# Layer 1 edge pass: destination indices spread over partitions by a matmul against a row of ones, and the Vector engine's setup before its opening semaphore credits

A Trainium2 kernel in raw Bass, reviewed for correctness before it was run.

## The reference

~~~python
import numpy as np
import jax
import jax.numpy as jnp
def _softmax(x, axis=-1):
    return jax.nn.softmax(x, axis=axis)
def _gelu(x):
    return jax.nn.gelu(x, approximate=True)
def _silu(x):
    return jax.nn.silu(x)
def _sigmoid(x):
    return jax.nn.sigmoid(x)
def _layernorm(x, axis=-1, eps=1e-05):
    m = jnp.mean(x, axis=axis, keepdims=True)
    v = jnp.var(x, axis=axis, keepdims=True)
    return (x - m) / jnp.sqrt(v + eps)
def _scatter_add(tgt, idx, src, axis=0):
    return tgt.at[idx].add(src)
def _segment_sum(src, seg, n):
    return jax.ops.segment_sum(src, seg, n)
kernel_name = 'mk_gnn_resnorm_d2_gnn_r8_3ecc0a'
def setup_inputs(seed: int=0):
    np.random.seed(seed)
    _w = jnp.asarray
    def _rec_inputs():
        import jax
        import jax.numpy as jnp
        _gk = jax.random.key(seed)
        x = -0.000202 + 1 * jax.random.normal(jax.random.fold_in(_gk, 1), (6250, 128), jnp.float32)
        _s = jax.random.randint(jax.random.fold_in(_gk, 2), (100000,), 0, 6250, jnp.int32)
        _d = jax.random.randint(jax.random.fold_in(_gk, 3), (100000,), 0, 6250, jnp.int32)
        _loop = jnp.arange(6250, dtype=jnp.int32)
        src = jnp.concatenate([_s, _d, _loop])
        dst = jnp.concatenate([_d, _s, _loop])
        _o = jnp.argsort(dst, stable=True)
        src = src[_o]
        dst = dst[_o]
        edge_attr_128 = -4.21973e-05 + 0.999841 * jax.random.normal(jax.random.fold_in(_gk, 11), (206250, 128), jnp.float32)
        edge_attr_16 = 0.000196303 + 1.00016 * jax.random.normal(jax.random.fold_in(_gk, 12), (206250, 16), jnp.float32)
        edge_weight1 = jax.random.uniform(jax.random.fold_in(_gk, 14), (206250, 1), jnp.float32, 0.0, 0.999999)
        return (x, src, dst, edge_attr_128, edge_attr_16, edge_weight1)
    x, src, dst, edge_attr_128, edge_attr_16, edge_weight1 = _rec_inputs()
    def _L0_gnn_setup():
        import jax, jax.numpy as jnp
        import numpy as np
        H, C = (4, 32)
        NEG_SLOPE = 0.2
        LN_EPS = 1e-05
        N_NODES = 6250
        N_EDGES = 200000
        IN_CH = 128
        EDGE_DIM = 16
        key = jax.random.key(seed)
        ks = jax.random.split(key, 10)
        sc = 0.1
        return {'x': jax.random.normal(ks[0], (N_NODES, IN_CH), jnp.float32), 'edge_index': jax.random.randint(ks[1], (2, N_EDGES), 0, N_NODES, jnp.int32), 'edge_attr': jax.random.normal(ks[2], (N_EDGES, EDGE_DIM), jnp.float32), 'W_lin': jax.random.normal(ks[3], (H * C, IN_CH), jnp.float32) * sc, 'W_edge': jax.random.normal(ks[4], (H * C, EDGE_DIM), jnp.float32) * sc, 'att_src': jax.random.normal(ks[5], (1, H, C), jnp.float32) * sc, 'att_dst': jax.random.normal(ks[6], (1, H, C), jnp.float32) * sc, 'att_edge': jax.random.normal(ks[7], (1, H, C), jnp.float32) * sc, 'bias': jnp.zeros((H * C,), jnp.float32), 'ln_gamma': jnp.ones((H * C,), jnp.float32), 'ln_beta': jnp.zeros((H * C,), jnp.float32)}
    _L0_gnn_all = _L0_gnn_setup()
    _L0_gnn_in = {k: v for k, v in _L0_gnn_all.items() if k in ('W_lin', 'W_edge', 'att_src', 'att_dst', 'att_edge', 'bias', 'ln_gamma', 'ln_beta')}
    del _L0_gnn_all
    def _L1_gnn_setup():
        import jax, jax.numpy as jnp
        import numpy as np
        N_NODES = 6250
        N_EDGES = 75000
        HIDDEN = 128
        N_HEADS = 8
        HEAD_DIM = HIDDEN // N_HEADS
        key = jax.random.key(seed)
        ks = jax.random.split(key, 7)
        x = jax.random.normal(ks[0], (N_NODES, HIDDEN), dtype=jnp.float32)
        w_ij = jax.random.normal(ks[1], (N_EDGES, HIDDEN), dtype=jnp.float32)
        edge_index = jax.random.randint(ks[2], (2, N_EDGES), 0, N_NODES, dtype=jnp.int64)
        cutoff = jax.random.uniform(ks[3], (N_EDGES, 1), dtype=jnp.float32)
        scale = 1.0 / np.sqrt(HIDDEN)
        Wq = jax.random.normal(ks[4], (HIDDEN, HIDDEN), dtype=jnp.float32) * scale
        Wk = jax.random.normal(ks[5], (HIDDEN, HIDDEN), dtype=jnp.float32) * scale
        Wv = jax.random.normal(ks[6], (HIDDEN, HIDDEN), dtype=jnp.float32) * scale
        return {'x': x, 'w_ij': w_ij, 'edge_index': edge_index, 'cutoff': cutoff, 'Wq': Wq, 'Wk': Wk, 'Wv': Wv}
    _L1_gnn_all = _L1_gnn_setup()
    _L1_gnn_in = {k: v for k, v in _L1_gnn_all.items() if k in ('Wq', 'Wk', 'Wv')}
    del _L1_gnn_all
    return {'x': x, 'src': src, 'dst': dst, 'edge_attr_128': edge_attr_128, 'edge_attr_16': edge_attr_16, 'edge_weight1': edge_weight1, 'L0_gnn_W_lin': _L0_gnn_in['W_lin'], 'L0_gnn_W_edge': _L0_gnn_in['W_edge'], 'L0_gnn_att_src': _L0_gnn_in['att_src'], 'L0_gnn_att_dst': _L0_gnn_in['att_dst'], 'L0_gnn_att_edge': _L0_gnn_in['att_edge'], 'L0_gnn_bias': _L0_gnn_in['bias'], 'L0_gnn_ln_gamma': _L0_gnn_in['ln_gamma'], 'L0_gnn_ln_beta': _L0_gnn_in['ln_beta'], 'L1_gnn_Wq': _L1_gnn_in['Wq'], 'L1_gnn_Wk': _L1_gnn_in['Wk'], 'L1_gnn_Wv': _L1_gnn_in['Wv']}
def reference(x, src, dst, edge_attr_128, edge_attr_16, edge_weight1, L0_gnn_W_lin, L0_gnn_W_edge, L0_gnn_att_src, L0_gnn_att_dst, L0_gnn_att_edge, L0_gnn_bias, L0_gnn_ln_gamma, L0_gnn_ln_beta, L1_gnn_Wq, L1_gnn_Wk, L1_gnn_Wv):
    import jax
    import jax.numpy as jnp
    def _L0_gnn_ref(x, edge_index, edge_attr, W_lin, W_edge, att_src, att_dst, att_edge, bias, ln_gamma, ln_beta):
        import jax, jax.numpy as jnp
        import numpy as np
        H, C = (4, 32)
        NEG_SLOPE = 0.2
        LN_EPS = 1e-05
        N_NODES = 6250
        N_EDGES = 200000
        IN_CH = 128
        EDGE_DIM = 16
        N = x.shape[0]
        src, dst = (edge_index[0], edge_index[1])
        xl = (x @ W_lin.T).reshape(N, H, C)
        ef = (edge_attr @ W_edge.T).reshape(-1, H, C)
        x_j = xl[src]
        x_i = xl[dst]
        alpha = (x_i * att_src).sum(-1) + (x_j * att_dst).sum(-1) + (ef * att_edge).sum(-1)
        alpha = jax.nn.leaky_relu(alpha, NEG_SLOPE)
        amax = jax.ops.segment_max(alpha, dst, num_segments=N)
        e = jnp.exp(alpha - amax[dst])
        denom = jax.ops.segment_sum(e, dst, num_segments=N)
        alpha = e / (denom[dst] + 1e-16)
        msg = x_j * alpha[..., None]
        out = jax.ops.segment_sum(msg, dst, num_segments=N)
        out = out.reshape(N, H * C) + bias
        out = out + x
        mu = out.mean(-1, keepdims=True)
        var = ((out - mu) ** 2).mean(-1, keepdims=True)
        out = (out - mu) / jnp.sqrt(var + LN_EPS) * ln_gamma + ln_beta
        return jax.nn.elu(out)
    def _L1_gnn_ref(x, w_ij, edge_index, cutoff, Wq, Wk, Wv):
        import jax, jax.numpy as jnp
        import numpy as np
        N_NODES = 6250
        N_EDGES = 75000
        HIDDEN = 128
        N_HEADS = 8
        HEAD_DIM = HIDDEN // N_HEADS
        n = x.shape[0]
        q = (x @ Wq.T).reshape(n, N_HEADS, HEAD_DIM)
        k = (x @ Wk.T).reshape(n, N_HEADS, HEAD_DIM)
        v = (x @ Wv.T).reshape(n, N_HEADS, HEAD_DIM)
        src = edge_index[0]
        dst = edge_index[1]
        q_i = q[dst]
        k_j = k[src]
        v_j = v[src]
        w = w_ij.reshape(-1, N_HEADS, HEAD_DIM)
        alpha = jnp.sum(q_i * w * k_j, axis=-1) / jnp.sqrt(jnp.float32(HEAD_DIM))
        alpha = alpha * cutoff
        msgs = alpha[..., None] * v_j
        out = jax.ops.segment_sum(msgs, dst, num_segments=n)
        return out.reshape(n, HIDDEN)
    edge_index = jnp.stack([src, dst])
    x = _layernorm(x + _L0_gnn_ref(x, edge_index, edge_attr_16, L0_gnn_W_lin, L0_gnn_W_edge, L0_gnn_att_src, L0_gnn_att_dst, L0_gnn_att_edge, L0_gnn_bias, L0_gnn_ln_gamma, L0_gnn_ln_beta), axis=-1)
    x = _layernorm(x + _L1_gnn_ref(x, edge_attr_128, edge_index, edge_weight1, L1_gnn_Wq, L1_gnn_Wk, L1_gnn_Wv), axis=-1)
    return x
_drawn_inputs = setup_inputs
def setup_inputs(seed=0):
    import zlib
    import numpy as np
    out = dict(_drawn_inputs(seed))
    spreads = {'L0_gnn_bias': (0.0, 0.1), 'L0_gnn_ln_gamma': (1.0, 0.2), 'L0_gnn_ln_beta': (0.0, 0.1)}
    factors = {}
    for name, (base, spread) in spreads.items():
        noise = np.random.default_rng([zlib.crc32(name.encode()), seed]).standard_normal(out[name].shape)
        drawn = base * np.exp(spread * noise) if base else spread * noise
        out[name] = jnp.asarray(drawn.astype(out[name].dtype))
    for name, factor in factors.items():
        out[name] = (out[name] * factor).astype(out[name].dtype)
    return out
~~~

## The kernel before

This version failed with a data race:

~~~text
RaceCondition: Single-core race (core 0)
READ(ring) without proper synchronization with prior op WRITE(ring) which is DVE instruction #2034, but this READ is only synchronized with DVE instructions through #2032.
Prior Instruction I-12220 : DVE Memset out=[dt.float32@ring_set+852816:[[26112, 1], [1, 126]]] mode=Const constant=1065353216 
Current Instruction I-11808 :  PE Matmult wait:S[onehot1T_made]>=R[PE_tmp_11805] out=[dt.float32@psum_set+2048:[[4096, 126], [1, 512]]] in=[dt.float32@dst_all0_set+32768:[[1024, 1], [1, 512]], dt.float32@ring_set+852816:[[26112, 1], [1, 126]]] start_tensor_calc=True stop_tensor_calc=True tile_size=(32, 128) tile_position=(32, 0) 
~~~

Parts that the change does not touch are left out, as marked.

~~~python
import numpy as np
import concourse.bass as bass
from concourse import mybir
F32 = mybir.dt.float32
BF16 = mybir.dt.bfloat16
I32 = mybir.dt.int32
ALU = mybir.AluOpType
ACT = mybir.ActivationFunctionType
AX = mybir.AxisListType
P = 128
NODES, FEAT = 6250, 128
EDGES = 206250
HEADS0, HEADS1 = 4, 8
EDGE_DIM = 16
GROUP = 8
CHUNK_GROUPS = 12
CHUNK_TILES = GROUP * CHUNK_GROUPS
RUNS = P // HEADS0
RUN = CHUNK_TILES * P // RUNS
RUN_TILES = RUN // P
TILES = -(-EDGES // P)
CHUNKS = -(-TILES // CHUNK_TILES)
# ... lines 23 to 25 left out
LAST_TILES = TILES - (CHUNKS - 1) * CHUNK_TILES
LAST_GROUPS = -(-LAST_TILES // GROUP)
NODE_BLOCKS = -(-(NODES + P) // P)
NODE_ROWS = NODE_BLOCKS * P
MROW = FEAT + HEADS0
XROW = MROW + HEADS0
PARTS = 3
WIN = 42
KWIN = PARTS * WIN
PASS_MUL, PASS_SHIFT = 25, 10
MAX_PASSES = (NODES * PASS_MUL >> PASS_SHIFT) + 1
BATCH = 5
BATCHES = NODE_BLOCKS // BATCH
RING_COLS = 2 * CHUNK_TILES * XROW
LN_EPS = 1e-5
SLOPE = 0.2
NEG = -1e30
# ... lines 43 to 59 left out
def program(nc, xT, xpad, src_idx0, src_tile, dst_tile, dst_row, dst_runs, base_rep, last_rep, base_row,
            ea_turned, ea, ew, w_linT, w_lin, att, w_edge, att_edge, wqkvT, rows, ident, iota, node_of, own_tile, sel, sel_heads, fold,
            out):
    S = nc.alloc_semaphore
    def sb(name, shape, dt=F32):
        return nc.alloc_sbuf_tensor(name, shape, dt).ap()
    x_table = nc.dram_tensor("x_table", [NODE_ROWS, XROW], F32, kind="Internal").ap()
    ai_table = nc.dram_tensor("ai_table", [NODE_ROWS, PARTS, HEADS0], BF16, kind="Internal").ap()
    q_table = nc.dram_tensor("q_table", [NODE_ROWS, PARTS, FEAT], BF16, kind="Internal").ap()
    kv_table = nc.dram_tensor("kv_table", [NODE_ROWS, 2 * FEAT], F32, kind="Internal").ap()
# ... lines 70 to 91 left out
    psum = nc.alloc_psum_tensor("psum", [P, 8 * 512], F32).ap()
# ... lines 93 to 112 left out
    AI = NODE_BLOCKS * HEADS0
# ... lines 114 to 129 left out
    PIECE_PAIRS = 5
    PIECES = NODE_BLOCKS // (2 * PIECE_PAIRS)
    PIECE_NODES = 2 * PIECE_PAIRS * P
    LOADS = ((0, 1), (1, 3), (3, PIECES))
# ... lines 134 to 244 left out
def layer0(nc, S, sb, shared):
    k = shared
    GP = GROUP * P
# ... lines 248 to 255 left out
    ROWS = CHUNK_GROUPS * HEADS0
# ... lines 257 to 313 left out
    HALF = CHUNK_GROUPS // 2
    STEPS = 5
    run_ends = [ahead[:, RUN - 1:RUN], cols[:, 0:1], cols[:, 1:2]]
    with nc.Block() as block:
# ... lines 318 to 347 left out
        def _(pool):
            ALL = 16 * CHUNK_TILES
# ... lines 350 to 364 left out
            PAIRS = CHUNKS // 2 - 1
# ... lines 366 to 664 left out
def between(nc, S, sb, shared):
    k = shared
    B = BATCH * FEAT
    DEN = HEADS0
# ... lines 669 to 942 left out
            first_norm(0, 0)
            with dve.Fori(0, BATCHES // 2 - 1) as i:
                for u in range(2):
                    n = 2 * i + u
                    first_sums(1 - u, n + 1)
                    second_sums(u, n, i)
                    first_norm(1 - u, n + 1)
            first_sums(1, BATCHES - 1)
            second_sums(0, BATCHES - 2, BATCHES // 2 - 1)
            first_norm(1, BATCHES - 1)
            second_sums(1, BATCHES - 1, BATCHES // 2 - 1)
def spread(dve, y, stats, mv, rstd):
    for b in range(BATCH):
        dve.bn_stats(stats[:, b, :], y[:, b, :])
    dve.drain()
    for b in range(BATCH):
        dve.bn_aggr(mv[:, b, :], stats[:, b, :])
    dve.drain()
    return dve.tensor_scalar(rstd, mv[:, :, 1], LN_EPS, None, ALU.add)
def layer1(nc, S, sb, shared):
    k = shared
    GP = GROUP * P
    SLOTS = 4
    cut = [0]
    def part(cols):
        cut[0] += cols
        return k["ring"][:, cut[0] - cols:cut[0]]
    tiles3 = lambda t: t.rearrange("p (t n) -> p t n", t=GROUP)
    kv = [tiles3(part(2 * GP)) for _ in range(SLOTS)]
    w = [tiles3(part(GP)) for _ in range(SLOTS)]
    q_win = [part(FEAT // 2).bitcast(BF16)[0:KWIN, :] for _ in range(SLOTS)]
    prod = tiles3(part(GP))
    iota_pass = k["bank"][0][:, 0:WIN]
    message = [tiles3(part(GP)) for _ in range(2)]
    idx = k["idx1"]
    alpha = k["bank"][0][:, P:P + GROUP * HEADS1]
    edge_w = part(GROUPS1 * GROUP)
    assert cut[0] <= RING_COLS - NODE_ROWS
    GW = GROUP * WIN
    onehot = [tiles3(k["work"][:, u * GW:(u + 1) * GW]) for u in range(SLOTS)]
    onehotT = [k["work"][:, SLOTS * GW + u * GP // 2:SLOTS * GW + (u + 1) * GP // 2].bitcast(BF16)[0:KWIN, :] for u in range(2)]
    dst_row = [k["dst_all"][u][0:1, :] for u in range(2)]
    dst_f = [k["dst_all"][u][32:33, :].bitcast(F32) for u in range(2)]
    dst_ps = k["wide"][0][0:KWIN, :]
    ones = part(KWIN)[32:33, :]
    sum_ps = k["bank"][1][:, 0:WIN]
    q_ps = [k["psum"][:, 2 * 512:4 * 512], k["wide"][1]]
    edge_w_in = S("edge_w_in")
    idx_in = S("idx1_in")
    TURNS = 3
    kv_in = [[S(f"kv_in{i}_{c}") for c in range(TURNS)] for i in range(SLOTS)]
    w_in = [S(f"w1_in{i}") for i in range(SLOTS)]
    q_in = [S(f"q_in{i}") for i in range(SLOTS)]
    kv_ready = S("kv_ready")
    dst_in = [S(f"dst1_in{i}") for i in range(2)]
    dst_copied = S("dst1_copied")
    dst_spread = S("dst1_spread")
    onehotT_made = S("onehot1T_made")
    q_spread = S("q_spread")
    q_used = S("q_used")
    msg_made = S("msg1_made")
    summed = S("summed1")
    added = S("added1")
    pool_gate = S("pool1_gate")
    sp_gate = S("sp1_gate")
    ROUNDS = -(-GROUPS1 // SLOTS)
    LAST_ROUND = GROUPS1 - (ROUNDS - 1) * SLOTS
    assert LAST_ROUND == 2 and ROUNDS > 2
    def counters(eng, name):
        return [counter(eng, f"{name}_{what}1") for what in ("groups", "rounds", "full_rounds")]
    def values(eng, counts):
        groups, rounds, full = (eng.snap(reg) for reg in counts)
        return groups, [rounds if j < LAST_ROUND else full for j in range(SLOTS)]
    def count_round(eng, counts, groups):
        eng.reg_add(counts[0], counts[0], groups)
        eng.reg_add(counts[1], counts[1], 1)
        if groups == SLOTS:
            eng.reg_add(counts[2], counts[2], 1)
    with nc.Block() as block:
        @block.sync
        def _(sp):
            passes = sp.value_load(k["passes_sb"][0:1, 0:1], min_val=1, max_val=MAX_PASSES)
            counts = counters(sp, "sp")
            regs = [sp.alloc_register(f"sp_base1{u}") for u in range(SLOTS)]
            def one_round(i, groups, r):
                n0, _ = values(sp, counts)
                starts = window_starts(sp, regs, k["base_sb"], SLOTS * i, r)
                for j in range(groups):
                    sp.wait_ge(dst_copied, n0 + j + 1)
                    sp.dma_start(dst_row[j % 2], k["dst_row"][0:1, bass.DynSlice((SLOTS * i + j) * GP, GP)])\
                      .then_inc(dst_in[j % 2], 16)
                    sp.wait_ge(msg_made, n0 + j + 1)
                    sp.dma_start(q_win[j], k["q_table"][bass.DynSlice(starts[j], WIN), :, :].rearrange("n s f -> (n s) f"))\
                      .then_inc(q_in[j], 16)
                    sp.dma_start(w[j].rearrange("p t f -> p (t f)"), k["ea"][bass.DynSlice(SLOTS * i + j, 1), :, :]
                                 .rearrange("o p n -> (o p) n")).then_inc(w_in[j], 16)
                count_round(sp, counts, groups)
            sp.dma_start(idx, k["src_tile"]).then_inc(idx_in, 16)
            with sp.Fori(0, passes) as r:
                wait_here(sp, msg_made, values(sp, counts)[0] + SLOTS, sp_gate)
                with sp.Fori(0, ROUNDS - 1) as i:
                    one_round(i, SLOTS, r)
                one_round(ROUNDS - 1, LAST_ROUND, r)
        @block.gpsimd
        def _(pool):
            passes = pool.value_load(k["passes_sb"][0:1, 0:1], min_val=1, max_val=MAX_PASSES)
            counts = counters(pool, "pool")
            LAG = 3
            def one_round(i, r):
                n0 = values(pool, counts)[0]
                groups = SLOTS if i < ROUNDS - 1 else LAST_ROUND
                for j in range(groups):
                    wait_here(pool, msg_made, n0 + j + 1, pool_gate)
                    for t in range(GROUP):
                        tile = (SLOTS * i + j) * GROUP + t
                        pool.indirect_dma_start(kv[j][:, t, :], None, k["kv_table"],
                                                bass.IndirectOffsetOnAxis(idx[:, tile:tile + 1], 0))\
                            .then_inc(kv_in[j][i % TURNS], 16)
                        if t == LAG and j:
                            arrived(i, j - 1, r)
                        elif t == LAG and i:
                            arrived(i - 1, SLOTS - 1, r)
                count_round(pool, counts, groups)
            def arrived(i, j, r):
                in_a_pass = -(-(ROUNDS - (j >= LAST_ROUND) - i % TURNS) // TURNS)
                times = r * in_a_pass + (i // TURNS + 1)
                wait_here(pool, kv_in[j][i % TURNS], times * (16 * GROUP), pool_gate)
                pool.sem_inc(kv_ready, 1)
            pool.wait_ge(idx_in, 16)
            with pool.Fori(0, passes) as r:
                wait_here(pool, msg_made, values(pool, counts)[0] + SLOTS, pool_gate)
                for i in range(ROUNDS):
                    one_round(i, r)
                arrived(ROUNDS - 1, LAST_ROUND - 1, r)
        @block.tensor
        def _(pe):
            passes = pe.value_load(k["passes_sb"][0:1, 0:1], min_val=1, max_val=MAX_PASSES)
            counts = counters(pe, "pe")
            def spread_dst(n, j):
                pe.wait_ge(dst_copied, n + 3)
                pe.wait_ge(onehotT_made, n + 2)
                for half in range(2):
                    last = pe.matmul(dst_ps[:, half * 512:(half + 1) * 512], ones, dst_f[j % 2][:, half * 512:(half + 1) * 512],
                                     start=True, stop=True)
                last.then_inc(dst_spread, 1)
            def spread(n, j, nth):
                pe.wait_ge(onehotT_made, n + 3)
                pe.wait_ge(q_in[j], 16 * (nth + 1))
                pe.wait_ge(q_used, n + 1)
                for t in range(GROUP):
                    last = pe.matmul(q_ps[j % 2][:, t * P:(t + 1) * P], onehotT[j % 2][:, t * P:(t + 1) * P], q_win[j],
                                     start=True, stop=True)
                last.then_inc(q_spread, 1)
            def sums(n, j):
                pe.wait_ge(msg_made, n + SLOTS + 1)
                pe.wait_ge(added, n + 1)
                for t in range(GROUP):
                    last = pe.matmul(sum_ps, message[j % 2][:, t, :], onehot[j][:, t, :],
                                     start=t == 0, stop=t == GROUP - 1)
                last.then_inc(summed, 1)
            def one_round(groups, last=False):
                n0, uses = values(pe, counts)
                for j in range(groups):
                    if groups == SLOTS:
                        ahead = (j + 2) % SLOTS
                        spread(n0 + j + 2, ahead, uses[ahead] if j < 2 else uses[ahead] + 1)
                        if not last or j < LAST_ROUND - 1:
                            spread_dst(n0 + j + 3, j + 3)
                    sums(n0 + j, j)
                count_round(pe, counts, groups)
            with pe.Fori(0, passes) as r:
                n0, uses = values(pe, counts)
                for j in range(2):
                    spread_dst(n0 + j, j)
                    spread(n0 + j, j, uses[j])
                spread_dst(n0 + 2, 2)
                with pe.Fori(0, ROUNDS - 2) as i:
                    one_round(SLOTS)
                one_round(SLOTS, True)
                one_round(LAST_ROUND)
        @block.scalar
        def _(act):
            act.wait_ge(idx_in, 16)
            act.dma_start(edge_w, k["ew"]).then_inc(edge_w_in, 16)
            passes = act.value_load(k["passes_sb"][0:1, 0:1], min_val=1, max_val=MAX_PASSES)
            pair = counter(act, "act_pair1")
            with act.Fori(0, passes) as r:
                with act.Fori(0, GROUPS1 // 2) as i:
                    n = act.snap(pair)
                    for u in range(2):
                        act.wait_ge(dst_in[u], 16 * (n + 1))
                        act.wait_ge(dst_spread, 2 * n + u + 1)
                        act.activation(dst_f[u], dst_row[u], ACT.Copy).then_inc(dst_copied, 1)
                    act.reg_add(pair, pair, 1)
        @block.vector
        def _(dve):
            passes = dve.value_load(k["passes_sb"][0:1, 0:1], min_val=1, max_val=MAX_PASSES)
            counts = counters(dve, "dve")
            regs = [dve.alloc_register(f"dve_base1{u}") for u in range(SLOTS)]
            before = dve.alloc_register("dve_base_before1")
            for credit, n in ((onehotT_made, 2), (dst_copied, 2), (dst_spread, 2), (q_spread, 2), (q_used, 2),
                              (msg_made, SLOTS), (added, 1)):
                dve.sem_inc(credit, n)
            dve.memset(k["sumT"], 0.0)
            dve.memset(ones, 1.0)
            dve.tensor_copy(iota_pass, k["iota_sb"])
            dve.tensor_copy(k["node_pass"], k["node_col"])
            dve.drain()
            dve.wait_ge(edge_w_in, 16)
            def make_onehot(i, n, j):
                dve.wait_ge(dst_spread, n + 3)
                dve.wait_ge(q_spread, n + 1)
                dve.tensor_scalar(onehotT[j % 2], dst_ps, k["base_f"][0:KWIN, bass.DynSlice(i, 1)],
                                  k["node_pass"][0:KWIN, :], ALU.subtract, ALU.is_equal).then_inc(onehotT_made, 1)
                dve.tensor_tensor(out=onehot[j], in0=iota_pass.unsqueeze(1).to_broadcast([P, GROUP, WIN]),
                                  in1=k["drel"][:, bass.DynSlice(i * GROUP, GROUP)].unsqueeze(2)
                                  .to_broadcast([P, GROUP, WIN]), op=ALU.is_equal)
            def messages(i, n, j, nth):
                dve.wait_ge(kv_ready, n + 1)
                dve.wait_ge(q_spread, n + 3)
                q = tiles3(q_ps[j % 2])
                dve.tensor_tensor(out=q, in0=q, in1=kv[j][:, :, 0:FEAT], op=ALU.mult)
                dve.drain()
                dve.wait_ge(w_in[j], 16 * (nth + 1))
                dve.tensor_tensor(out=prod, in0=q, in1=w[j], op=ALU.mult).then_inc(q_used, 1)
                dve.drain()
                dve.tensor_reduce(out=alpha, in_=prod.rearrange("p t (h d) -> p (t h) d", h=HEADS1),
                                  axis=AX.X, op=ALU.add)
                dve.drain()
                by_tile = alpha.rearrange("p (t h) -> p t h", h=HEADS1)
                dve.scalar_tensor_tensor(
                    out=by_tile, in0=by_tile, scalar=(FEAT // HEADS1) ** -0.5,
                    in1=edge_w[:, bass.DynSlice(i * GROUP, GROUP)].unsqueeze(2).to_broadcast([P, GROUP, HEADS1]),
                    op0=ALU.mult, op1=ALU.mult)
                dve.drain()
                dve.tensor_tensor(
                    out=message[j % 2].rearrange("p t (h d) -> p t h d", h=HEADS1),
                    in0=kv[j][:, :, FEAT:].rearrange("p t (h d) -> p t h d", h=HEADS1),
                    in1=by_tile.unsqueeze(3).to_broadcast([P, GROUP, HEADS1, FEAT // HEADS1]),
                    op=ALU.mult).then_inc(msg_made, 1)
            def add(n, j, start):
                dve.wait_ge(summed, n + 1)
                window = k["sumT"][:, bass.DynSlice(start, WIN)]
                dve.tensor_tensor(out=window, in0=window, in1=sum_ps, op=ALU.add).then_inc(added, 1)
            def one_round(i, groups, first, r):
                n0, uses = values(dve, counts)
                starts = window_starts(dve, regs, k["base_sb"], SLOTS * i, r)
                for j in range(groups):
                    if groups == SLOTS:
                        make_onehot(SLOTS * i + j + 2, n0 + j + 2, (j + 2) % SLOTS)
                    messages(SLOTS * i + j, n0 + j, j, uses[j])
                    if j:
                        add(n0 + j - 1, j - 1, starts[j - 1])
                    elif not first:
                        add(n0 - 1, SLOTS - 1, dve.snap(before, min_val=0, max_val=NODES))
                dve.reg_mov(before, starts[groups - 1])
                count_round(dve, counts, groups)
            with dve.Fori(0, passes) as r:
                n0 = values(dve, counts)[0]
                for j in range(2):
                    make_onehot(j, n0 + j, j)
                one_round(0, SLOTS, True, r)
                with dve.Fori(1, ROUNDS - 1) as i:
                    one_round(i, SLOTS, False, r)
                one_round(ROUNDS - 1, LAST_ROUND, False, r)
                dve.drain()
                add(values(dve, counts)[0] - 1, LAST_ROUND - 1, dve.snap(before, min_val=0, max_val=NODES))
                dve.drain()
                for numbers in (k["node_pass"], iota_pass):
                    dve.tensor_scalar(numbers, numbers, float(WIN), None, ALU.add)
                dve.drain()
def final(nc, S, sb, shared):
    k = shared
    B = BATCH * FEAT
    blocks = lambda t: t.rearrange("p (b f) -> p b f", b=BATCH)
    sT = [k["ring"][:, u * B:(u + 1) * B] for u in range(2)]
    y = [k["ring"][:, (2 + u) * B:(3 + u) * B] for u in range(2)]
    o = [k["ring"][:, (4 + u) * B:(5 + u) * B] for u in range(2)]
    at = 6 * B
    stats, mv, less, rstd, shift = ([k["ring"][:, at + (2 * c + u) * 32:][:, 0:width] for u in range(2)]
                                    for c, width in enumerate((6 * BATCH, 2 * BATCH, BATCH, BATCH, BATCH)))
    half_neg = k["ring"][:, at + 320:at + 320 + BATCH]
    x1 = k["x1_rows"]
    copied = S("copied2")
    turned = S("turned2")
    added = S("added2")
    var_made = S("var2_made")
    rstd_made = S("rstd2_made")
    made = S("made2")
    written = [S(f"written{i}") for i in range(2)]
    with nc.Block() as block:
        @block.scalar
        def _(act):
            def copy(u, n):
                act.activation(sT[u], k["sumT"][:, bass.DynSlice(n * B, B)], ACT.Copy).then_inc(copied, 1)
            def batch(u, n, times_written, more):
                if more:
                    act.wait_ge(turned, n + 1)
                    copy(u, n + 2)
                act.wait_ge(rstd_made, n + 1)
                if times_written is not None:
                    act.wait_ge(written[u], 16 * times_written)
                for b in range(BATCH):
                    last = act.activation(o[u][:, b * FEAT:(b + 1) * FEAT], y[u][:, b * FEAT:(b + 1) * FEAT], ACT.Identity,
                                          bias=shift[u][:, b:b + 1], scale=rstd[u][:, b:b + 1])
                last.then_inc(made, 1)
            for u in range(2):
                copy(u, u)
            for u in range(2):
                batch(u, u, None, True)
            with act.Fori(1, BATCHES // 2 - 1) as i:
                for u in range(2):
                    batch(u, 2 * i + u, i, True)
            for u in range(2):
                batch(u, BATCHES - 2 + u, BATCHES // 2 - 1, False)
        @block.gpsimd
        def _(pool):
            pool.memset(half_neg, -0.5)
            pool.drain()
            with pool.Fori(0, BATCHES // 2) as i:
                for u in range(2):
                    pool.wait_ge(var_made, 2 * i + u + 1)
                    pool.tensor_tensor(out=rstd[u], in0=rstd[u], in1=half_neg, op=ALU.pow)
                    pool.drain()
                    pool.tensor_tensor(out=shift[u], in0=less[u], in1=rstd[u], op=ALU.mult).then_inc(rstd_made, 1)
        @block.tensor
        def _(pe):
            with pe.Fori(0, BATCHES // 2) as i:
                for u in range(2):
                    pe.wait_ge(copied, 2 * i + u + 1)
                    pe.wait_ge(added, 2 * i + u + 1)
                    for b in range(BATCH):
                        last = pe.transpose(k["wide"][u][:, b * P:(b + 1) * P], sT[u][:, b * P:(b + 1) * P], k["ident_sb"])
                    last.then_inc(turned, 1)
        @block.vector
        def _(dve):
            dve.sem_inc(added, 2)
            dve.sem_inc(made, 2)
            with dve.Fori(0, BATCHES // 2) as i:
                for u in range(2):
                    n = 2 * i + u
                    dve.wait_ge(turned, n + 1)
                    dve.wait_ge(made, n + 1)
                    dve.tensor_tensor(out=y[u], in0=k["wide"][u][:, 0:B], in1=x1[:, bass.DynSlice(n * B, B)], op=ALU.add)\
                       .then_inc(added, 1)
                    dve.drain()
                    means = blocks(mv[u])
                    spread(dve, blocks(y[u]), blocks(stats[u]), means, rstd[u])
                    dve.tensor_scalar(less[u], means[:, :, 0], -1.0, None, ALU.mult).then_inc(var_made, 1)
        @block.sync
        def _(sp):
            with sp.Fori(0, BATCHES // 2) as i:
                for u in range(2):
                    n = 2 * i + u
                    sp.wait_ge(made, n + 3)
                    sp.dma_start(k["out"][bass.DynSlice(n * BATCH * P, BATCH * P), :].rearrange("(b p) f -> p b f", p=P),
                                 blocks(o[u])).then_inc(written[u], 16)
            for u in range(2):
                sp.wait_ge(written[u], 16 * (BATCHES // 2))
def kernel(x, src, dst, edge_attr_128, edge_attr_16, edge_weight1, L0_gnn_W_lin, L0_gnn_W_edge,
           L0_gnn_att_src, L0_gnn_att_dst, L0_gnn_att_edge, L0_gnn_bias, L0_gnn_ln_gamma, L0_gnn_ln_beta,
           L1_gnn_Wq, L1_gnn_Wk, L1_gnn_Wv):
    import concourse.bacc as bacc
    from concourse.bass_utils import run_bass_kernel_spmd
    f32, i32 = np.float32, np.int32
    x = np.asarray(x)
    src, dst = np.asarray(src).astype(i32), np.asarray(dst).astype(i32)
    slots = TILES0 * P
    src_p = np.concatenate([src, np.zeros(slots - EDGES, i32)])
    dst_p = np.concatenate([dst, np.full(slots - EDGES, NODES, i32)])
    slots1 = GROUPS1 * GROUP * P
    ea = np.concatenate([np.asarray(edge_attr_128), np.zeros((slots1 - EDGES, FEAT), f32)])
    ea16 = np.concatenate([np.asarray(edge_attr_16), np.zeros((slots - EDGES, EDGE_DIM), f32)])
    ew = np.concatenate([np.asarray(edge_weight1)[:, 0], np.zeros(slots1 - EDGES, f32)])
    xpad = np.concatenate([x, np.zeros((NODE_ROWS - NODES, FEAT), f32)])
    per_chunk = dst_p.reshape(CHUNKS, RUNS, RUN)
    around = np.concatenate([np.array([-1], i32), dst_p, np.array([-1], i32)])
    runs = np.stack([around[n * RUN:n * RUN + RUN + 2] for n in range(CHUNKS * RUNS)])
    dst_runs = np.tile(runs.reshape(CHUNKS, 1, RUNS, RUN + 2), (1, HEADS0, 1, 1)).reshape(CHUNKS, P, RUN + 2)
    group_ends = dst_p.reshape(GROUPS0, GROUP * P)
    def by_head(vector):
        v = np.asarray(vector).reshape(HEADS0, -1)
        m = np.zeros((HEADS0, v.shape[1], HEADS0), f32)
        for h in range(HEADS0):
            m[h, :, h] = v[h]
        return m.reshape(-1, HEADS0)
    sel4 = np.zeros((P, HEADS0), f32)
    sel4[np.arange(HEADS0) * RUNS, np.arange(HEADS0)] = 1
    arrays = {
        "xT": xpad.T, "xpad": xpad,
        "src_idx0": src_p.reshape(CHUNKS, CHUNK_TILES, P).transpose(0, 2, 1),
        "src_tile": src_p[:slots1].reshape(GROUPS1 * GROUP, P).T,
        "dst_tile": dst_p.reshape(TILES0, P).T,
        "dst_runs": dst_runs,
        "base_rep": np.broadcast_to(group_ends[:, 0], (P, GROUPS0)),
        "last_rep": np.broadcast_to(group_ends[:, -1], (P, GROUPS0)),
        "base_row": group_ends[:, 0].reshape(1, GROUPS0),
        "dst_row": dst_p.reshape(1, -1),
        "ea_turned": ea16.reshape(GROUPS0, GROUP, P, EDGE_DIM).transpose(0, 1, 3, 2).reshape(GROUPS0, P, P),
        "ea": ea.reshape(GROUPS1, GROUP, P, FEAT).transpose(0, 2, 1, 3).reshape(GROUPS1, P, GROUP * FEAT), "ew": ew.reshape(GROUPS1 * GROUP, P).T,
        "w_linT": np.asarray(L0_gnn_W_lin).T[:, np.arange(FEAT).reshape(HEADS0, -1).T.ravel()], "w_lin": np.asarray(L0_gnn_W_lin),
        "att": np.concatenate([by_head(L0_gnn_att_dst), by_head(L0_gnn_att_src)], axis=1),
        "w_edge": np.tile(np.asarray(L0_gnn_W_edge), (1, GROUP)), "att_edge": by_head(L0_gnn_att_edge),
        "wqkvT": np.concatenate([np.asarray(m).T for m in (L1_gnn_Wq, L1_gnn_Wk, L1_gnn_Wv)], axis=1),
        "rows": np.broadcast_to(np.concatenate([np.asarray(v) for v in (L0_gnn_bias, L0_gnn_ln_gamma, L0_gnn_ln_beta)]),
                                (P, 3 * FEAT)),
        "ident": np.eye(P, dtype=f32),
        "node_of": (np.arange(P) // PARTS).astype(f32).reshape(P, 1),
        "own_tile": np.kron(np.eye(GROUP, dtype=f32), np.ones((EDGE_DIM, HEADS0), f32)),
        "iota": np.broadcast_to(np.arange(WIN, dtype=f32), (P, WIN)),
        "sel": np.tile(sel4, (1, FEAT // HEADS0)),
# ... lines 1354 to 1358 left out
    args = {name: nc.dram_tensor(f"{name}_dram", list(a.shape), mybir.dt.from_np(a.dtype), kind="ExternalInput").ap()
            for name, a in arrays.items()}
    args["out"] = nc.dram_tensor("out_dram", [NODE_ROWS, FEAT], F32, kind="ExternalOutput").ap()
# ... lines 1362 to 1365 left out
~~~

## The change

Layer 1 needs each group's 1024 destination indices on all 126 window partitions. The indices are loaded as one row, converted to float by ScalarE, and multiplied by a row of ones on TensorE, so that PSUM holds a copy on every partition for the one-hot comparison. The edit fills `ones` and drains VectorE before any opening credit is given, so TensorE cannot reach the first spreading matmul until the row has been written. The remaining setup, which only VectorE uses, stays after the credits.

~~~diff
--- before.py
+++ after.py
@@ -1139,13 +1139,14 @@
             passes = dve.value_load(k["passes_sb"][0:1, 0:1], min_val=1, max_val=MAX_PASSES)
             counts = counters(dve, "dve")
             regs = [dve.alloc_register(f"dve_base1{u}") for u in range(SLOTS)]
             before = dve.alloc_register("dve_base_before1")
+            dve.memset(ones, 1.0)
+            dve.drain()
             for credit, n in ((onehotT_made, 2), (dst_copied, 2), (dst_spread, 2), (q_spread, 2), (q_used, 2),
                               (msg_made, SLOTS), (added, 1)):
                 dve.sem_inc(credit, n)
             dve.memset(k["sumT"], 0.0)
-            dve.memset(ones, 1.0)
             dve.tensor_copy(iota_pass, k["iota_sb"])
             dve.tensor_copy(k["node_pass"], k["node_col"])
             dve.drain()
             dve.wait_ge(edge_w_in, 16)
~~~

## The check

The check is the build for the chip, then a run in the instruction-level simulator with its race detector on. The run must end, and the outputs must be finite and agree with the reference within bounds. The ways it can end:

A. it passes
B. a data race: two accesses to the same memory (SBUF, PSUM or DRAM) that nothing orders, a PSUM bank conflict among them
C. a semaphore race: a wait that different increments can meet, or an increment or clear that is not ordered with a wait and can change what the wait sees
D. deadlock or hang: instructions wait on each other for ever, whether the build finds the cycle, the simulator stops, or the run times out
E. NaN or inf turns up in an output or on the way
F. wrong values: finite, but they differ from the reference by more than the check allows
G. a read of memory that was never written or still holds another tile's data, or an access out of bounds
H. the build refuses the kernel: no space, an operand or instruction that the hardware rules do not allow, or a check of the builder such as low-precision accumulation
I. the chip stops the program with an error

## The review, before the run

**The reported race.** `ones` is written once by VectorE and read by every `spread_dst`. TensorE waits `onehotT_made >= n + 2`, which the opening credit of 2 meets at n = 0. The memset and `dve.drain()` now precede every `sem_inc`, so the credit carries the write. `sumT`, `iota_pass` and `node_pass` are still written after the credits. Only VectorE touches them in this block, and a drain follows, so they are safe.

**Buffers checked**
- `dst_row[u]`: SP waits `dst_copied >= n0 + j + 1`, so copy g-2 is done. Safe.
- `dst_f[u]`: ScalarE waits `dst_spread >= 2 * n + u + 1`, so spread g-2 is done. Safe.
- `dst_ps` (banks 4 and 5): TensorE waits until one-hots 0..n-1 are made, and VectorE waits `dst_spread >= n + 3`. Ordered both ways.
- `onehotT`: rewritten after `q_spread >= n + 1`, so spread n-2 is done. Safe.
- `onehot[j]` and `message`: `add` of group n-2 has already waited for `summed`. Safe.
- `q_ps`: `q_used >= n + 1` covers group n-2. Safe.
- `sum_ps`: `added >= n + 1`. Safe.
- `q_win`, `w`, `kv`: refilled after `msg_made` shows group n-4 consumed. Safe.
- PSUM: each VectorE instruction takes one PSUM tensor input. `alpha` and `iota_pass` share bank 0, used by VectorE alone. `q_ps`, `dst_ps` and `sum_ps` have separate banks.
- Mixed increments: `dst_copied` gets 2 from VectorE, then one per ScalarE copy. The first copy needs SP to have seen the credit, so no wait is ambiguous.
- Ring space: `ones` occupies columns 17232 to 17357, below the reserved last 6400 of 26112.

**Counts over a pass.** The trace puts `ones` at column 17232, which gives `edge_w` 1616 columns and GROUPS1 = 202. Hence ROUNDS = 51 and LAST_ROUND = 2.

VectorE makes one-hots 0 and 1, then `SLOTS * i + j + 2` over 50 full rounds. That is 202 in all. Each waits `dst_spread >= n + 3`, so group n needs n + 1 spreads beyond the credit of 2.

TensorE spreads as follows:
- The prologue calls `spread_dst` for groups 0, 1 and 2.
- `Fori(0, ROUNDS - 2)` runs 49 rounds of four, giving groups 3 to 198.
- `one_round(SLOTS, True)` has n0 = 196 and the guard `if not last or j < LAST_ROUND - 1`. With LAST_ROUND = 2 this is `j < 1`, so only j = 0 passes, giving group 199.
- `one_round(LAST_ROUND)` has groups = 2, so it skips both spreading calls.

The total is 200. Groups 200 and 201, due at j = 1 and j = 2, are never spread. The guard should admit j + 3 < SLOTS + LAST_ROUND, which is j < 3.

**Consequence in pass 0.** In round 49 at j = 2, VectorE enters `make_onehot(200)` and waits `dst_spread >= 203`. The semaphore stops at 2 + 200 = 202, and only TensorE can raise it. TensorE at j = 2 enters `spread(200)` and waits `onehotT_made >= 203`. That one also stands at 202, and only VectorE's blocked call raises it.

ScalarE can still copy group 201, since it needs only `dst_spread >= 202`, but no engine can free the pair. `passes` has a minimum of 1, so this round is always reached.

Earlier rounds do not hang. `spread_dst(n + 3)` needs SP past group n + 2, which needs messages only through n-2.

**Numerics.** Indices times 1.0 are exact in fp32, and only the 126 written partitions of `dst_ps` are read.

**Least trusted place:** the `j < LAST_ROUND - 1` guard in TensorE's `one_round`. An unnoticed race in an earlier round is the main alternative.

A 3%, B 6%, C 2%, D 84%, E 1%, F 2%, G 1%, H 1%, I 0%.

Forecast: D

## The result

The version deadlocked.

~~~text
DeadlockException: Deadlock detected!
simulate(): machine quiescent with 5 timeline(s) still parked — deadlock:
  core 0 I-12529: parked on SemWait { wait: SyncWait { sync_type: semaphore, id: 206, ant_name: Some("dst1_spread"), wait_mode: sem_ge_reg, wait_value: None, wait_reg: Some("DVE_tmp_12526") }, receive_overhead_ns: 11 }
  core 0 I-12723: parked on SemWait { wait: SyncWait { sync_type: semaphore, id: 97, ant_name: Some("barrier_Pool_Activation_PE_DVE_SP_release"), wait_mode: sem_ge_imm, wait_value: Some(1), wait_reg: None }, receive_overhead_ns: 4 }
  core 0 I-12729: parked on SemWait { wait: SyncWait { sync_type: semaphore, id: 97, ant_name: Some("barrier_Pool_Activation_PE_DVE_SP_release"), wait_mode: sem_ge_imm, wait_value: Some(1), wait_reg: None }, receive_overhead_ns: 0 }
  core 0 I-12731: parked on SemWait { wait: SyncWait { sync_type: semaphore, id: 96, ant_name: Some("barrier_Pool_Activation_PE_DVE_SP_gather"), wait_mode: sem_ge_imm, wait_value: Some(4), wait_reg: None }, receive_overhead_ns: 8 }
  core 0 I-13186: parked on SemWait { wait: SyncWait { sync_type: semaphore, id: 207, ant_name: Some("onehot1T_made"), wait_mode: sem_ge_reg, wait_value: None, wait_reg: Some("PE_tmp_12060") }, receive_overhead_ns: 12 }
  Core 0: DVE waits for PE, PE waits for DVE.
  The program has branches, so an instruction said to be still to come may never run.
  Core 0: DVE is stuck at I-12529 (EventSemaphore, just before kernel.py:1156): dst1_spread (Sem206) is 202 and must be >= 203. PE I-11809 (Matmult, kernel.py:1085) adds 1 on each pass of its loop, and PE is stuck in that loop at I-13186; 7 more instructions would add to it.
  Core 0: PE is stuck at I-13186 (FusedRegOps, just before kernel.py:1093): onehot1T_made (Sem207) is 202 and must be >= 203. DVE I-12243 (TensorScalarPtr, kernel.py:1156) adds 1 on each pass of its loop, and DVE is stuck in that loop at I-12529; 9 more instructions would add to it.
  Core 0: PL is stuck at I-12731 (EventSemaphore, just before kernel.py:1261): barrier_Pool_Activation_PE_DVE_SP_gather (Sem96) is 2 and must be >= 4. ACT I-12982 (Drain, just after kernel.py:1247) would add 1, but comes 50 instructions after I-12723, where ACT is stuck; 5 more instructions would add to it.
  Core 0: ACT is stuck at I-12723 (EventSemaphore, just before kernel.py:1238): barrier_Pool_Activation_PE_DVE_SP_release (Sem97) is 0 and must be >= 1. PL I-12732 (EventSemaphore, just before kernel.py:1261) would add 4, but comes 1 instruction after I-12731, where PL is stuck; 1 more instruction would add to it.
  ... the rest is left out
~~~

## The repair

A later version passed the same check. Against the failing version:

~~~diff
--- before.py
+++ after.py
@@ -1100,19 +1100,19 @@
                     last = pe.matmul(sum_ps, message[j % 2][:, t, :], onehot[j][:, t, :],
                                      start=t == 0, stop=t == GROUP - 1)
                 last.then_inc(summed, 1)
             def one_round(groups, last=False):
                 n0, uses = values(pe, counts)
                 for j in range(groups):
                     if groups == SLOTS:
                         ahead = (j + 2) % SLOTS
                         spread(n0 + j + 2, ahead, uses[ahead] if j < 2 else uses[ahead] + 1)
-                        if not last or j < LAST_ROUND - 1:
+                        if not last or j + 3 < SLOTS + LAST_ROUND:
                             spread_dst(n0 + j + 3, j + 3)
                     sums(n0 + j, j)
                 count_round(pe, counts, groups)
             with pe.Fori(0, passes) as r:
                 n0, uses = values(pe, counts)
                 for j in range(2):
                     spread_dst(n0 + j, j)
                     spread(n0 + j, j, uses[j])
                 spread_dst(n0 + 2, 2)
~~~

## Why

The fault is the guard in TensorE's `one_round`, `if not last or j < LAST_ROUND - 1:`. It drops two of the 202 calls to `spread_dst`. The change under review did not touch this line.

**Sizes.** `EDGES = 206250` at 1024 edges per group gives GROUPS1 = 202. `ROUNDS` is then 51 and `LAST_ROUND` is 2, as the assert demands.

**Spreads made.** The prologue spreads groups 0, 1 and 2. `Fori(0, ROUNDS - 2)` runs 49 rounds of four and reaches group 198. `one_round(SLOTS, True)` starts at n0 = 196, and the guard is `j < 1`, so it spreads only group 199. `one_round(LAST_ROUND)` has `groups == 2` and spreads nothing. That makes 200 spreads. With the opening credit of 2, `dst_spread` stops at 202, the value the tool prints.

**TensorE in code order, in `one_round(SLOTS, True)`:**
- j = 0: `spread(198)`, `spread_dst(199)`, `sums(196)`.
- j = 1: `spread(199)`, no `spread_dst(200)`, `sums(197)`.
- j = 2: `spread(200)`, which waits `onehotT_made >= 203`. It stands at 202, from 200 one-hots and a credit of 2. This is the stop at I-13186.

**VectorE in code order, at i = 49 of its loop:** the one-hots and messages at j = 0 and 1 are done. At j = 2 it enters `make_onehot(200)`, whose first wait is `dst_spread >= 203`. This is the stop at I-12529. The increment of `onehotT_made` comes after that wait.

VectorE therefore waits for a spread that TensorE passed by without issuing, and TensorE waits for the one-hot that VectorE cannot start. The "7 more instructions" do not help. The code emits eight `spread_dst` calls per pass body (3 + 4 + 1). In this pass all of them lie before TensorE's stop.

**The other engines are only followers.** ScalarE's last copy of the pass needs `dst_spread >= 202`, which holds, so it reached the barrier after the block. That it left its loop over passes also implies that this run had a single pass. Pool stands at the barrier's gather, which has 2 of the 4 arrivals it needs.

**The reviewed change.** Moving `dve.memset(ones, 1.0)` and a drain ahead of the credits orders the write before TensorE's first read. No race was reported before the hang. The earlier version has the same guard, and its run ended at the race. That it would have hung at the same group follows from the code and is not run.

**The repair.** Its one changed line, `if not last or j + 3 < SLOTS + LAST_ROUND:`, admits j = 0, 1 and 2, which are groups 199, 200 and 201. It rejects j = 3, which would be group 202 and does not exist. The total becomes 3 + 196 + 3 = 202, and `dst_spread` reaches 204, just what `make_onehot(201)` asks for. At j = 1, `spread_dst(200)` needs `onehotT_made >= 202` and `dst_copied >= 203`, and both can be met. This cures the fault: the missing work is issued and no wait is loosened. The diff holds nothing else, and that version passed.

**Not settled.** If the inference of one pass holds, the carry of the counts into a second pass was not exercised by the failing run. By the arithmetic each pass now adds 202 to `dst_spread`, as `counts` expects.

## On a chip

The fault would hang a chip as well, because the two semaphores are part of the program and no engine is left that could raise either one. This rests on the code and on the Trainium skill's page "Debugging Trainium Hangs", which names an unsatisfiable set of semaphore waits as a usual cause of kernel hangs.

## The review in hindsight

The review forecast D and named the cause. What decided it was counting one producer over the whole pass and setting it against the consumer: 3 + 196 + 1 = 200 spreads against 202 one-hots. It got the number of groups from the column of `ones` in the race message, then evaluated the guard with `LAST_ROUND` = 2 to `j < 1`.

It also placed the stop exactly. It put VectorE at `dst_spread >= 203` with the semaphore at 202, and TensorE at `onehotT_made >= 203` with that semaphore also at 202. The tool prints the same four numbers.

It did not stop at the edited lines, which were sound, and looked for the fault in code the change leaves alone. Its remark that ScalarE could still copy group 201 agrees with ScalarE being found at the later barrier. No real flaw stands out.

## What to carry to other kernels

When a software pipeline runs ahead by a fixed number of groups, count every producer call over prologue, steady loop, last full round and short round, and compare the total with the consumer's. Evaluate each tail guard with the actual numbers: here a lead of three needed `j + 3 < SLOTS + LAST_ROUND`, and the written guard fell two calls short. A run that ends in a race says nothing about the code after that point, so a fix of the race calls for a check of the loop tails too.
